# A change to a kernel

A Trainium2 kernel in Tile for eight cores. Each change is traced through the code before it is run; then its result is given, and at the end why.

## The inputs

From the reference program:

~~~python
kernel_name = 'mk_prb_d1_jaxref_r8_bf7ebf'
~~~

The reference program's inputs, by name, type and shape, before any split over the cores:

~~~text
L0_attn_x: bfloat16 [2, 1024, 256]
L0_attn_norm_w: bfloat16 [256]
L0_attn_norm_b: bfloat16 [256]
L0_attn_x_proj_w: bfloat16 [256, 256]
L0_attn_dt_proj_w: bfloat16 [256, 128]
L0_attn_dt_proj_b: bfloat16 [256]
L0_attn_A_log: bfloat16 [256, 64]
L0_attn_D_param: bfloat16 [256]
L0_attn_out_proj_w: bfloat16 [256, 256]
L0_ffn_gate_w: bfloat16 [64, 256]
L0_ffn_gate_bias: bfloat16 [64]
L0_ffn_w_up_shared: bfloat16 [256, 512]
L0_ffn_w_down_shared: bfloat16 [512, 256]
L0_ffn_w1_experts: bfloat16 [64, 256, 128]
L0_ffn_w2_experts: bfloat16 [64, 128, 256]
~~~

## The kernel

This version passes the check below. Lines that stand in the diff are not repeated here, as marked.

~~~python
# ... lines 1 to 3 stand in the diff
dt = mybir.dt
ALU = mybir.AluOpType
AF = mybir.ActivationFunctionType
BF = dt.bfloat16
F32 = dt.float32
QUARTER = ("core_b", "hbm")
def input_shard_spec():
    return {
        "L0_attn_x": ("core_a", None, None),
        "L0_attn_dt_proj_w": (QUARTER, None),
        "L0_attn_dt_proj_b": (QUARTER,),
# ... lines 15 to 70 stand in the diff
        G.affine_select(out=ident[:], in_=ones[:], pattern=[[-1, 128]], compare_op=ALU.is_equal,
                        fill=0.0, base=0, channel_multiplier=1)
# ... lines 73 to 277 stand in the diff
            gs = tl("gs", [128, 2, 8], F32)
            V.tensor_add(out=gs[:].rearrange("p a b -> p (a b)"), in0=m8[:, :, 0], in1=m8[:, :, 1])
            g8 = tl("g8", [128, 2, 8], F32)
            t8 = tl("t8", [128, 2, 8], F32)
            mk = tl("mk", [128, 2, 8], F32)
            ms = tl("ms", [128, 2, 64], F32)
            for t in range(2):
                V.max(out=g8[:, t, :], in_=gs[:, t, :])
            V.tensor_tensor(out=mk[:], in0=gs[:], in1=g8[:, :, 3:4].to_broadcast([128, 2, 8]), op=ALU.is_ge)
            V.tensor_scalar(out=mk[:], in0=mk[:], scalar1=1.0, scalar2=1e30, op0=ALU.subtract, op1=ALU.mult)
            for t in range(2):
                V.tensor_add(out=ms[:, t, :].rearrange("p (a b) -> p a b", b=8),
                             in0=sb[:, t, :].rearrange("p (a b) -> p a b", b=8),
                             in1=mk[:, t, :].unsqueeze(2).to_broadcast([128, 8, 8]))
                V.max(out=t8[:, t, :], in_=ms[:, t, :])
            V.tensor_tensor(out=ms[:], in0=ms[:], in1=t8[:, :, 5:6].to_broadcast([128, 2, 64]), op=ALU.is_ge)
            V.tensor_mul(out=ms[:], in0=ms[:], in1=sc[:])
            sm = tl("ssum", [128, 2], F32)
# ... lines 296 to 302 stand in the diff
            wps = bank([64, 256], BF)
# ... lines 304 to 326 stand in the diff
            incs = {}
            def send(i, yb):
                j0, j1 = sends[i]
# ... lines 330 to 421 stand in the diff
~~~

## The check

Each version is built for the chip and then run in the instruction-level simulator with its race detector on. The run must end, and the outputs must be finite and agree with the reference within bounds. A version can fail by a data race, a semaphore race, a deadlock, NaN or inf, wrong values, a read of memory that it has not written, or a refusal by the build. The simulator fills memory that was never written with NaN and refuses most reads of bytes that still belong to an earlier tile. Tile gives a tile its slot at its first write; tiles of one tag take their slots in the order in which the code first writes them, while other ready work may be reordered; a deadlock over slots is found when the kernel is built.

## Change 1, to the kernel above

~~~diff
--- before.py
+++ after.py
@@ -1,3 +1,4 @@
+import ml_dtypes
 import numpy as np
 import concourse.bass as bass
 from concourse import mybir
@@ -15,56 +16,47 @@
         "L0_attn_A_log": (QUARTER, None),
     }
 def kernel(tc, ins, outs):
+    with tc.manual_schedule():
+        _body(tc, ins, outs)
+def _body(tc, ins, outs):
     nc = tc.nc
     V, S, G, T, SY = nc.vector, nc.scalar, nc.gpsimd, nc.tensor, nc.sync
     ins = {n: t[tuple(slice(None) for _ in t.shape)] for n, t in ins.items()}
     out = outs[0][:, :, :]
     NJ, GJ = 32, 4
-    NPE = 3
+    NH = 4
     EPS = 1e-5
-    S.preload_act_table_set("natural_log_exp_and_others")
     scr_u = nc.dram_tensor("scr_u", [64, 1024], BF)[:, :]
     scr_w = nc.dram_tensor("scr_w", [64, 256], BF)[:, :]
-    eye = nc.inline_tensor(np.eye(256, dtype=np.float32), name="eye256")[:, :]
+    eye = nc.inline_tensor(np.eye(256).astype(ml_dtypes.bfloat16), name="eye256")[:, :]
     with tc.sbuf_pool(name="c", bufs=1) as P, tc.psum_pool(name="ps", bufs=1) as PS:
         def tl(name, shape, d=F32, **kw):
             return P.tile(shape, d, name=name, **kw)
-        def bank(shape, d=F32):
-            return PS.tile(shape, d, name="hp", bufs=2)
-        def two_banks(p=128):
-            return PS.tile([p, 1024], F32, name="dtp", bufs=2)
+        def bank(shape, d=F32, tag="hp"):
+            return PS.tile(shape, d, name=tag, bufs=2 if tag == "hp" else 1)
+        def two_banks():
+            return PS.tile([128, 1024], F32, name="dtp", bufs=2)
         xs = tl("xs", [128, 10, 256], BF)
         x_in = ins["L0_attn_x"]
-        for h in range(2):
+        def load_x(h):
             SY.dma_start(out=xs[:, h * 4 : h * 4 + 4, :],
                          in_=x_in[0, h * 512 : (h + 1) * 512, :].rearrange("(t p) d -> p t d", p=128))
+        load_x(0)
         xpw = tl("xpw", [128, 2, 256], BF)
         S.dma_start(out=xpw[:], in_=ins["L0_attn_x_proj_w"].rearrange("(a p) d -> p a d", p=128))
         dtw = tl("dtw", [64, 128], BF)
-        S.dma_start(out=dtw[:], in_=ins["L0_attn_dt_proj_w"])
+        SY.dma_start(out=dtw[:], in_=ins["L0_attn_dt_proj_w"])
         vec = tl("vec", [128, 3, 2], BF)
-        for i, nm in enumerate(("L0_attn_norm_w", "L0_attn_norm_b", "L0_attn_D_param")):
+        for i, nm in enumerate(("L0_attn_norm_w", "L0_attn_norm_b")):
             S.dma_start(out=vec[:, i, :], in_=ins[nm].rearrange("(p k) -> p k", k=2))
-        dtb = tl("dtb", [64, 1], BF)
-        S.dma_start(out=dtb[:], in_=ins["L0_attn_dt_proj_b"].unsqueeze(1))
-        alog = tl("alog", [64, 64], BF)
-        S.dma_start(out=alog[:], in_=ins["L0_attn_A_log"])
+        S.preload_act_table_set("natural_log_exp_and_others")
+        load_x(1)
         pid = SY.partition_id()
         q = pid % 4
-        seqf = tl("seqf", [128, 2, 64], F32)
-        SY.dma_start(out=seqf[:], in_=eye[:, bass.ds(q * 64, 64)].rearrange("(p k) m -> p k m", k=2))
+        seq = tl("seq", [128, 2, 64], BF)
+        SY.dma_start(out=seq[:], in_=eye[:, bass.ds(q * 64, 64)].rearrange("(p k) m -> p k m", k=2))
         SY.dma_start(out=xs[:, 8:10, :],
                      in_=x_in[0, bass.ds(q * 256, 256), :].rearrange("(t p) d -> p t d", p=128))
-        gw = tl("gw", [64, 256], BF)
-        SY.dma_start(out=gw[:], in_=ins["L0_ffn_gate_w"])
-        gb = tl("gb", [128, 64], BF)
-        SY.dma_start(out=gb[:], in_=ins["L0_ffn_gate_bias"].unsqueeze(0).to_broadcast([128, 64]))
-        wo = tl("wo", [128, 2, 256], BF)
-        SY.dma_start(out=wo[:], in_=ins["L0_attn_out_proj_w"].rearrange("(a p) d -> p a d", p=128))
-        wup = tl("wup", [128, 2, 512], BF)
-        SY.dma_start(out=wup[:], in_=ins["L0_ffn_w_up_shared"].rearrange("(p k) i -> p k i", k=2))
-        wdn = tl("wdn", [128, 4, 256], BF)
-        SY.dma_start(out=wdn[:], in_=ins["L0_ffn_w_down_shared"].rearrange("(b p) d -> p b d", p=128))
         ones = tl("ones", [128, 128], BF)
         G.memset(ones[:], 1.0)
         ident = tl("ident", [128, 128], BF)
@@ -73,205 +65,225 @@
         lneps = tl("lneps", [128, 2])
         G.memset(lneps[:, 0:1], EPS * EPS)
         G.memset(lneps[:, 1:2], EPS)
-        sel = tl("sel", [64, 32, 2, 64], BF)
+        dtb = tl("dtb", [128, 1], BF)
+        for hb in range(2):
+            G.dma_start(out=dtb[hb * 64 : hb * 64 + 64], in_=ins["L0_attn_dt_proj_b"].unsqueeze(1))
+        alog = tl("alog", [64, 64], BF)
+        G.dma_start(out=alog[:], in_=ins["L0_attn_A_log"])
+        ident2 = tl("ident2", [128, 64], BF)
+        G.tensor_add(out=ident2[:], in0=ident[:, 0:64], in1=ident[:, 64:128])
+        sel = tl("sel", [128, 32, 2, 64], BF)
         for dh in range(2):
             G.tensor_copy(out=sel[:, :, dh, :],
-                          in_=ident[0:64, dh * 32 : dh * 32 + 32].unsqueeze(2).to_broadcast([64, 32, 64]))
-        seq = tl("seq", [128, 2, 64], BF)
-        G.tensor_copy(out=seq[:], in_=seqf[:])
-        Wc = tl("Wc", [128, 64 * 128], BF)
-        G.memset(Wc[:].bitcast(F32), 0.0)
-        identf = tl("identf", [128, 128], F32)
-        G.tensor_copy(out=identf[:], in_=ident[:])
+                          in_=ident2[:, dh * 32 : dh * 32 + 32].unsqueeze(2).to_broadcast([128, 32, 64]))
         vecf = tl("vecf", [128, 3, 2])
-        V.tensor_copy(out=vecf[:], in_=vec[:])
-        dtbf = tl("dtbf", [64, 1])
-        V.tensor_copy(out=dtbf[:], in_=dtb[:])
-        ps = bank([128, 64], BF)
-        T.transpose(ps[:], dtw[:], ident[0:64, 0:64])
-        dtwT = tl("dtwT", [128, 64], BF)
-        V.tensor_copy(out=dtwT[:], in_=ps[:])
-        GT = tl("GT", [128, 2, 64], BF)
-        ps = bank([128, 2, 64])
-        for k in range(2):
-            T.matmul(ps[:, k, :], lhsT=xpw[:, 0, k::2], rhs=dtwT[:], start=True, stop=True)
-        V.tensor_copy(out=GT[:], in_=ps[:])
-        xpB = tl("xpB", [128, 2, 2, 64], BF)
-        xpC = tl("xpC", [128, 2, 2, 64], BF)
-        ps = bank([128, 2, 128], BF)
-        for k in range(2):
-            T.transpose(ps[:, k, :], xpw[:, 1, k::2], ident[:])
-        for d2 in range(2):
-            V.tensor_copy(out=xpB[:, :, d2, :], in_=ps[:, :, 0:64])
-            S.activation(xpC[:, :, d2, :], ps[:, :, 64:128], AF.Copy)
+        G.tensor_copy(out=vecf[:, 0:2], in_=vec[:, 0:2])
+        dtbf = tl("dtbf", [128, 1])
+        G.tensor_copy(out=dtbf[:], in_=dtb[:])
         alogd = tl("alogd", [64, 2, 64], BF)
         G.tensor_copy(out=alogd[:], in_=alog[:].unsqueeze(1).to_broadcast([64, 2, 64]))
-        ps = bank([128, 64])
-        T.matmul(ps[:], lhsT=alogd[:].rearrange("p a b -> p (a b)"), rhs=ident[0:64, 0:64], start=True, stop=True)
-        Asc = tl("Asc", [128, 32])
-        S.activation(Asc[0:64, :], ps[0:64, 0:32], AF.Exp)
-        S.activation(Asc[64:128, :], ps[64:128, 32:64], AF.Exp)
-        G.tensor_scalar_mul(out=Asc[:], in0=Asc[:], scalar1=-1.0)
         st = tl("st", [128, 10, 6])
         mv = tl("mv", [128, 10, 2])
         rr = tl("rr", [128, 8])
         r1 = tl("r1", [128, 2])
         Brep = tl("Brep", [128, 1024], BF)
-        dth = tl("dth", [64, 1024], BF)
-        uT = tl("uT", [64, 1024], BF)
+        dth = tl("dth", [128, 2, 256], BF)
+        uT = tl("uT", [128, 2, 256], BF)
         xhat = tl("hg", [128, 4, 1024], BF, bufs=3)
         xhat = xhat[:].rearrange("p a b -> p (a b)")[:, 0:2048].rearrange("p (t d) -> p t d", d=256)
         xnT = tl("hg", [128, 4, 1024], BF, bufs=3)
-        zps = two_banks(64)
-        zc = tl("dA", [128, 1024], F32, bufs=3)
-        for h in range(2):
-            sl = slice(h * 512, (h + 1) * 512)
-            for t in range(h * 4, h * 4 + 4):
-                V.bn_stats(out=st[:, t, :], in_=xs[:, t, :])
-                V.bn_aggr(out=mv[:, t, :], in_=st[:, t, :])
+        dtwT = tl("dtwT", [128, 64], BF)
+        GT = tl("GT", [128, 2, 64], BF)
+        xpB = tl("xpB", [128, 2, 2, 64], BF)
+        xpC = tl("xpC", [128, 2, 2, 64], BF)
+        Asc = tl("Asc", [128, 32])
+        def stats(t):
+            V.bn_stats(out=st[:, t, :], in_=xs[:, t, :])
+            V.bn_aggr(out=mv[:, t, :], in_=st[:, t, :])
+        def rstd(h):
             rh = rr[:, h * 4 : h * 4 + 4]
             S.activation(rh, mv[:, h * 4 : h * 4 + 4, 1], AF.Ln, scale=1.0 + EPS, bias=lneps[:, 0:1])
             S.activation(rh, rh, AF.Exp, scale=-0.5)
-            for t in range(h * 4, h * 4 + 4):
-                V.tensor_scalar(out=xhat[:, t, :], in0=xs[:, t, :], scalar1=mv[:, t, 0:1], scalar2=rr[:, t : t + 1],
-                                op0=ALU.subtract, op1=ALU.mult)
+        def normal(t):
+            V.tensor_scalar(out=xhat[:, t, :], in0=xs[:, t, :], scalar1=mv[:, t, 0:1], scalar2=rr[:, t : t + 1],
+                            op0=ALU.subtract, op1=ALU.mult)
+        def xpose(h):
+            pss = [bank([128, 512], BF) for _ in range(2)]
+            for t in range(4):
+                for k in range(2):
+                    T.transpose(pss[k][:, t * 128 : (t + 1) * 128], xhat[:, h * 4 + t, k::2], ident[:])
+            return pss
+        def xn_act(h, ps):
+            S.activation(xnT[:, 0, h * 512 : h * 512 + 512], ps[:], AF.Identity, scale=vecf[:, 0, 0:1], bias=vecf[:, 1, 0:1])
+        def xn_dve(h, ps):
+            V.tensor_scalar(out=xnT[:, 1, h * 512 : h * 512 + 512], in0=ps[:], scalar1=vecf[:, 0, 1:2],
+                            scalar2=vecf[:, 1, 1:2], op0=ALU.mult, op1=ALU.add)
+        def halves_mm(tag, w, h):
+            ps = bank([128, 256], tag=tag)
+            for hb in range(2):
+                c0 = h * 512 + hb * 256
+                for k in range(2):
+                    T.matmul(ps[hb * 64 : hb * 64 + 64, :], lhsT=w[:, k, :], rhs=xnT[:, k, c0 : c0 + 256],
+                             start=k == 0, stop=k == 1)
+            return ps
+        zcs = {}
+        def sp_clip(h, zps):
+            zc = zcs[h] = tl("zc", [128, 256], F32, bufs=2)
+            V.tensor_scalar(out=zc[:], in0=zps[:], scalar1=dtbf[:, 0:1], scalar2=30.0, op0=ALU.add, op1=ALU.min)
+        def sp_act(h):
+            zc = zcs[h]
+            S.activation(zc[:], zc[:], AF.Exp)
+            S.activation(zc[:], zc[:], AF.Ln, bias=1.0)
+        def sp_max(h, zps):
+            V.scalar_tensor_tensor(out=dth[:, h, :], in0=zps[:], scalar=dtbf[:, 0:1], in1=zcs[h][:],
+                                   op0=ALU.add, op1=ALU.max)
+        def make_u(h, xqp):
+            V.tensor_mul(out=uT[:, h, :], in0=xqp[:], in1=dth[:, h, :])
+            for hb in range(2):
+                c0 = h * 512 + hb * 256
+                SY.dma_start(out=scr_u[:, c0 : c0 + 256], in_=uT[hb * 64 : hb * 64 + 64, h, :])
+        def b_mm(h):
+            bps = bank([128, 512])
             for k in range(2):
-                ps = bank([128, 512], BF)
-                for t in range(4):
-                    T.transpose(ps[:, t * 128 : (t + 1) * 128], xhat[:, h * 4 + t, k::2], ident[:])
-                if k == 0:
-                    S.activation(xnT[:, k, sl], ps[:], AF.Identity, scale=vecf[:, 0, k : k + 1], bias=vecf[:, 1, k : k + 1])
-                else:
-                    V.tensor_scalar(out=xnT[:, k, sl], in0=ps[:], scalar1=vecf[:, 0, k : k + 1],
-                                    scalar2=vecf[:, 1, k : k + 1], op0=ALU.mult, op1=ALU.add)
-            for k in range(2):
-                T.matmul(zps[:, sl], lhsT=GT[:, k, :], rhs=xnT[:, k, sl], start=k == 0, stop=k == 1)
-            V.tensor_scalar(out=zc[0:64, sl], in0=zps[:, sl], scalar1=dtbf[:, 0:1], scalar2=30.0, op0=ALU.add, op1=ALU.min)
-            S.activation(zc[0:64, sl], zc[0:64, sl], AF.Exp)
-            S.activation(zc[0:64, sl], zc[0:64, sl], AF.Ln, bias=1.0)
-            V.scalar_tensor_tensor(out=dth[:, sl], in0=zps[:, sl], scalar=dtbf[:, 0:1], in1=zc[0:64, sl],
-                                   op0=ALU.add, op1=ALU.max)
-            xqp = PS.tile([64, 512], F32, name="yp", bufs=1)
-            for k in range(2):
-                T.matmul(xqp[:], lhsT=seq[:, k, :], rhs=xnT[:, k, sl], start=k == 0, stop=k == 1)
-            V.tensor_mul(out=uT[:, sl], in0=xqp[:], in1=dth[:, sl])
-            SY.dma_start(out=scr_u[:, sl], in_=uT[:, sl])
-            bps = PS.tile([128, 512], F32, name="acc", bufs=1)
-            for k in range(2):
-                T.matmul(bps[:], lhsT=xpB[:, k].rearrange("p a b -> p (a b)"), rhs=xnT[:, k, sl], start=k == 0, stop=k == 1)
-            S.activation(Brep[:, sl], bps[:], AF.Copy)
-        zb = tl("zb", [128, 512], BF)
-        yall = tl("yall", [128, 8, 32, 16], BF)
-        zall = tl("zall", [128, 8, 512], BF)
-        xn1T = tl("xn1T", [128, 2, 256], BF)
-        WoTp = tl("WoTp", [128, 2, 256], BF)
-        WoTD = tl("WoTD", [128, 2, 256], BF)
-        w1s, w2s, wbs, ubs = {}, {}, {}, {}
-        def load_wbc(c):
-            w = wbs[c] = tl("wbc", [128, 16, 256], BF, bufs=2)
-            SY.dma_start(out=w[:], in_=scr_w[c * 16 : c * 16 + 16, :].unsqueeze(0).to_broadcast([128, 16, 256]))
-        def load_experts(c):
-            sl = slice(c * 8, c * 8 + 8)
-            w1 = w1s[c] = tl("w1", [128, 8, 256], BF, bufs=3)
-            w2 = w2s[c] = tl("w2", [128, 8, 256], BF, bufs=3)
-            SY.dma_start(out=w1[:], in_=ins["L0_ffn_w1_experts"][sl].rearrange("e (p k) i -> p e (k i)", k=2))
-            SY.dma_start(out=w2[:], in_=ins["L0_ffn_w2_experts"][sl].rearrange("e p d -> p e d"))
-        def load_u(c):
-            ub = ubs[c] = tl("ub", [128, 4, 1024], BF, bufs=3)
+                T.matmul(bps[:], lhsT=xpB[:, k].rearrange("p a b -> p (a b)"), rhs=xnT[:, k, h * 512 : h * 512 + 512],
+                         start=k == 0, stop=k == 1)
+            return bps
+        def b_act(h, bps):
+            S.activation(Brep[:, h * 512 : h * 512 + 512], bps[:], AF.Copy)
+        ubs = {}
+        def new_u(c):
+            ubs[c] = tl("ub", [128, 4, 1024], BF, bufs=3)
+        def load_u(c, sl=slice(0, 1024)):
+            n = sl.stop - sl.start
             for dh in range(2):
-                SY.dma_start(out=ub[dh * 64 : dh * 64 + 64],
-                             in_=scr_u[dh * 32 + c * 4 : dh * 32 + c * 4 + 4, :].unsqueeze(0).to_broadcast([64, 4, 1024]))
-        def spread(src, j):
+                SY.dma_start(out=ubs[c][dh * 64 : dh * 64 + 64, :, sl],
+                             in_=scr_u[dh * 32 + c * 4 : dh * 32 + c * 4 + 4, sl].unsqueeze(0).to_broadcast([64, 4, n]))
+        def spread(ps, src, j, h):
+            for hb in range(2):
+                T.matmul(ps[:, hb * 256 : hb * 256 + 256],
+                         lhsT=sel[hb * 64 : hb * 64 + 64, j].rearrange("p a b -> p (a b)"),
+                         rhs=src[hb * 64 : hb * 64 + 64, h, :], start=True, stop=True)
+        dAs, dbs, pu = {}, {}, {}
+        def half_front(j, h, on_pe):
+            ps = two_banks()
+            spread(ps[:, 0:512], dth, j, h)
+            if on_pe:
+                spread(ps[:, 512:1024], uT, j, h)
+                pu[j, h] = ps
+            dA = dAs[j, h] = tl("dA", [128, 1024], F32, bufs=4)
+            S.activation(dA[:, 0:512], ps[:, 0:512], AF.Exp, scale=Asc[:, j : j + 1])
+        def half_db(j, h):
+            db = dbs[j, h] = tl("dbx", [128, 1024], BF, bufs=4)
+            sl = slice(h * 512, h * 512 + 512)
+            if (j, h) in pu:
+                V.tensor_mul(out=db[:, 0:512], in0=pu[j, h][:, 512:1024], in1=Brep[:, sl])
+            else:
+                G.tensor_mul(out=db[:, 0:512], in0=ubs[j // 4][:, j % 4, sl], in1=Brep[:, sl])
+        def half_scan(j, h, hg):
+            V.tensor_tensor_scan(out=hg[:, j % GJ, h * 512 : h * 512 + 512], data0=dAs[j, h][:, 0:512],
+                                 data1=dbs[j, h][:, 0:512], initial=hg[:, j % GJ, 511:512] if h else 0.0,
+                                 op0=ALU.mult, op1=ALU.add)
+        def front(j):
             ps = two_banks()
             for h in range(2):
-                T.matmul(ps[:, h * 512 : (h + 1) * 512], lhsT=sel[:, j].rearrange("p a b -> p (a b)"),
-                         rhs=src[:, h * 512 : (h + 1) * 512], start=True, stop=True)
-            return ps
-        def ssm_tile(j, hg):
-            ps = spread(dth, j)
-            dA = tl("dA", [128, 1024], F32, bufs=3)
+                spread(ps[:, h * 512 : h * 512 + 512], dth, j, h)
+            dA = dAs[j] = tl("dA", [128, 1024], F32, bufs=4)
             S.activation(dA[:], ps[:], AF.Exp, scale=Asc[:, j : j + 1])
-            dbx = tl("dbx", [128, 1024], BF, bufs=4)
-            if j < NPE:
-                ps = spread(uT, j)
-                V.tensor_mul(out=dbx[:], in0=ps[:], in1=Brep[:])
-            else:
-                G.tensor_mul(out=dbx[:], in0=ubs[j // 4][:, j % 4, :], in1=Brep[:])
-            V.tensor_tensor_scan(out=hg[:, j % GJ, :], data0=dA[:], data1=dbx[:], initial=0.0,
+            db = dbs[j] = tl("dbx", [128, 1024], BF, bufs=4)
+            G.tensor_mul(out=db[:], in0=ubs[j // 4][:, j % 4, :], in1=Brep[:])
+        def scan(j, hg):
+            V.tensor_tensor_scan(out=hg[:, j % GJ, :], data0=dAs[j][:], data1=dbs[j][:], initial=0.0,
                                  op0=ALU.mult, op1=ALU.add)
-        state = {"first": True}
-        def accumulate(lhsT, rhs, last):
-            for t in range(2):
-                T.matmul(acc[:, t, :], lhsT=lhsT(t), rhs=rhs, start=state["first"] and t == 0, stop=last,
-                         skip_group_check=True)
-            state["first"] = False
-        def expert_pair(e0, on_pool):
-            hp = bank([128, 2, 256])
-            for i in range(2):
-                for k in range(2):
-                    if e0 < 64:
-                        lw = w1s[e0 // 8][:, e0 % 8 + i, k * 128 : (k + 1) * 128]
-                    else:
-                        lw = wup[:, k, (e0 - 64 + i) * 128 : (e0 - 63 + i) * 128]
-                    T.matmul(hp[:, i, :], lhsT=lw, rhs=xn1T[:, k, :], start=k == 0, stop=k == 1)
-            r = tl("r", [128, 2, 256], BF, bufs=3)
-            S.activation(r[:], hp[:], AF.Relu)
-            s = tl("s", [128, 2, 256], BF, bufs=3)
-            S.activation(s[:], r[:], AF.Square)
-            a = s
-            if e0 < 64:
-                a = tl("a", [128, 2, 256], BF, bufs=3)
-                (G if on_pool else V).tensor_mul(out=a[:], in0=s[:], in1=wbs[e0 // 16][:, e0 % 16 : e0 % 16 + 2, :])
-            for i in range(2):
-                rhs = w2s[e0 // 8][:, e0 % 8 + i, :] if e0 < 64 else wdn[:, e0 - 64 + i, :]
-                accumulate(lambda t: a[:, i, t * 128 : (t + 1) * 128], rhs, False)
-        def y_group(hg, yb, slot):
-            yp = PS.tile([128, 64], F32, name="yp", bufs=1)
-            for r in range(64):
-                T.matmul(yp[:].rearrange("p (a b) -> p a b", b=16), lhsT=Wc[:, r * 128 : (r + 1) * 128],
-                         rhs=hg[:, :, r::64], start=r == 0, stop=r == 63)
-            S.activation(yb[:, slot * 64 : slot * 64 + 64], yp[:], AF.Copy)
-        def c_weights():
-            cps = bank([128, 64])
-            for k in range(2):
-                T.matmul(cps[:], lhsT=xpC[:, k].rearrange("p a b -> p (a b)"), rhs=xnT[:, k, 0:64],
-                         start=k == 0, stop=k == 1)
-            V.tensor_copy(out=Wc[0:64, 0:8192:130], in_=cps[0:64, :])
-            V.tensor_copy(out=Wc[64:128, 1:8192:130], in_=cps[64:128, :])
-        def router():
-            for t in (8, 9):
-                V.bn_stats(out=st[:, t, :], in_=xs[:, t, :])
-                V.bn_aggr(out=mv[:, t, :], in_=st[:, t, :])
+        ps = bank([128, 64], BF, tag="yp")
+        T.transpose(ps[:], dtw[:], ident[0:64, 0:64])
+        S.activation(dtwT[:], ps[:], AF.Copy)
+        gps = bank([128, 2, 64], tag="acc")
+        for k in range(2):
+            T.matmul(gps[:, k, :], lhsT=xpw[:, 0, k::2], rhs=dtwT[:], start=True, stop=True)
+        S.activation(GT[:], gps[:], AF.Copy)
+        pbc = bank([128, 2, 128], BF, tag="yp")
+        for k in range(2):
+            T.transpose(pbc[:, k, :], xpw[:, 1, k::2], ident[:])
+        for t in range(4):
+            stats(t)
+        rstd(0)
+        stats(4)
+        stats(5)
+        for t in range(4):
+            normal(t)
+        S.activation(xpB[:], pbc[:, :, 0:64].unsqueeze(2).to_broadcast([128, 2, 2, 64]), AF.Copy)
+        xps = xpose(0)
+        xn_act(0, xps[0])
+        xn_dve(0, xps[1])
+        zps0 = halves_mm("acc", GT, 0)
+        sp_clip(0, zps0)
+        stats(6)
+        stats(7)
+        sp_act(0)
+        S.activation(xpC[:], pbc[:, :, 64:128].unsqueeze(2).to_broadcast([128, 2, 2, 64]), AF.Copy)
+        xqp0 = halves_mm("yp", seq, 0)
+        bps0 = b_mm(0)
+        aps = bank([128, 64])
+        T.matmul(aps[:], lhsT=alogd[:].rearrange("p a b -> p (a b)"), rhs=ident[0:64, 0:64], start=True, stop=True)
+        S.activation(Asc[0:64, :], aps[0:64, 0:32], AF.Exp)
+        S.activation(Asc[64:128, :], aps[64:128, 32:64], AF.Exp)
+        G.tensor_scalar_mul(out=Asc[:], in0=Asc[:], scalar1=-1.0)
+        sp_max(0, zps0)
+        make_u(0, xqp0)
+        new_u(0)
+        load_u(0, slice(0, 512))
+        b_act(0, bps0)
+        rstd(1)
+        gw = tl("gw", [64, 256], BF)
+        SY.dma_start(out=gw[:], in_=ins["L0_ffn_gate_w"])
+        gb = tl("gb", [128, 64], BF)
+        SY.dma_start(out=gb[:], in_=ins["L0_ffn_gate_bias"].unsqueeze(0).to_broadcast([128, 64]))
+        wo = tl("wo", [128, 2, 256], BF)
+        SY.dma_start(out=wo[:], in_=ins["L0_attn_out_proj_w"].rearrange("(a p) d -> p a d", p=128))
+        SY.dma_start(out=vec[:, 2, :], in_=ins["L0_attn_D_param"].rearrange("(p k) -> p k", k=2))
+        wup = tl("wup", [128, 2, 512], BF)
+        SY.dma_start(out=wup[:], in_=ins["L0_ffn_w_up_shared"].rearrange("(p k) i -> p k i", k=2))
+        wdn = tl("wdn", [128, 4, 256], BF)
+        SY.dma_start(out=wdn[:], in_=ins["L0_ffn_w_down_shared"].rearrange("(b p) d -> p b d", p=128))
+        identf = tl("identf", [128, 128], F32)
+        G.tensor_copy(out=identf[:], in_=ident[:])
+        Wc = tl("Wc", [128, 64 * 128], BF)
+        G.memset(Wc[:].bitcast(F32), 0.0)
+        xn1T = tl("xn1T", [128, 2, 256], BF)
+        xn1 = tl("xn1", [128, 2, 256], F32)
+        xn1Tf = tl("xn1Tf", [128, 2, 256], F32)
+        gwT = tl("gwT", [128, 2, 64], F32)
+        sc = tl("sc", [128, 2, 64], F32)
+        sb = tl("sb", [128, 2, 64], F32)
+        m8 = tl("m8", [128, 16, 8], F32)
+        rw = tl("rw", [128, 2, 64], BF)
+        def router_a():
             S.activation(r1[:], mv[:, 8:10, 1], AF.Ln, bias=lneps[:, 1:2])
             S.activation(r1[:], r1[:], AF.Exp, scale=-0.5)
-            xn1 = tl("xn1", [128, 2, 256], F32)
             for t in range(2):
                 V.tensor_scalar(out=xn1[:, t, :], in0=xs[:, 8 + t, :], scalar1=mv[:, 8 + t, 0:1],
                                 scalar2=r1[:, t : t + 1], op0=ALU.subtract, op1=ALU.mult)
-            xn1Tf = tl("xn1Tf", [128, 2, 256], F32)
+        def router_b():
+            ps = bank([128, 128], BF)
+            for k in range(2):
+                T.transpose(ps[:, k * 64 : (k + 1) * 64], gw[:, k::2], ident[0:64, 0:64])
+            S.activation(gwT[:].rearrange("p a b -> p (a b)"), ps[:], AF.Copy)
             for k in range(2):
                 ps = bank([128, 256])
                 for t in range(2):
                     T.transpose(ps[:, t * 128 : (t + 1) * 128], xn1[:, t, k::2], identf[:])
-                V.tensor_copy(out=xn1Tf[:, k, :], in_=ps[:])
-                S.activation(xn1T[:, k, :], ps[:], AF.Copy)
-            gwT = tl("gwT", [128, 2, 64], F32)
-            ps = bank([128, 128], BF)
-            for k in range(2):
-                T.transpose(ps[:, k * 64 : (k + 1) * 64], gw[:, k::2], ident[0:64, 0:64])
-            V.tensor_copy(out=gwT[:].rearrange("p a b -> p (a b)"), in_=ps[:])
+                S.activation(xn1Tf[:, k, :], ps[:], AF.Copy)
+            G.tensor_copy(out=xn1T[:], in_=xn1Tf[:])
             lps = bank([128, 2, 64])
             for t in range(2):
                 for k in range(2):
                     T.matmul(lps[:, t, :], lhsT=xn1Tf[:, k, t * 128 : (t + 1) * 128], rhs=gwT[:, k, :],
                              start=k == 0, stop=k == 1)
-            sc = tl("sc", [128, 2, 64], F32)
-            sb = tl("sb", [128, 2, 64], F32)
             S.activation(sc[:], lps[:], AF.Exp, scale=-1.0)
             S.activation(sc[:], sc[:], AF.Ln, bias=1.0)
             S.activation(sc[:], sc[:], AF.Exp, scale=-1.0)
+        def router_c():
             V.tensor_add(out=sb[:], in0=sc[:], in1=gb[:].unsqueeze(1).to_broadcast([128, 2, 64]))
-            m8 = tl("m8", [128, 16, 8], F32)
             for t in range(2):
                 for g in range(8):
                     V.max(out=m8[:, t * 8 + g, :], in_=sb[:, t, g * 8 : g * 8 + 8])
@@ -296,7 +308,6 @@
             V.reduce_sum(out=sm[:], in_=ms[:], axis=mybir.AxisListType.X)
             V.tensor_scalar_add(out=sm[:], in0=sm[:], scalar1=1e-20)
             V.reciprocal(out=sm[:], in_=sm[:])
-            rw = tl("rw", [128, 2, 64], BF)
             for t in range(2):
                 V.tensor_scalar(out=rw[:, t, :], in0=ms[:, t, :], scalar1=sm[:, t : t + 1], scalar2=2.5,
                                 op0=ALU.mult, op1=ALU.mult)
@@ -304,23 +315,130 @@
             for t in range(2):
                 T.transpose(wps[:, t * 128 : (t + 1) * 128], rw[:, t, :], ident[:])
             wT = tl("wT", [64, 256], BF)
-            V.tensor_copy(out=wT[:], in_=wps[:])
+            S.activation(wT[:], wps[:], AF.Copy)
             SY.dma_start(out=scr_w, in_=wT[:])
+        def c_weights():
+            cps = bank([128, 64])
+            for k in range(2):
+                T.matmul(cps[:], lhsT=xpC[:, k].rearrange("p a b -> p (a b)"), rhs=xnT[:, k, 0:64],
+                         start=k == 0, stop=k == 1)
+            S.activation(Wc[0:64, 0:8192:130], cps[0:64, :], AF.Copy)
+            S.activation(Wc[64:128, 1:8192:130], cps[64:128, :], AF.Copy)
+        hg = tl("hg", [128, GJ, 1024], BF, bufs=3)
+        half_front(0, 0, True)
+        for t in range(4, 8):
+            normal(t)
+        half_db(0, 0)
+        half_scan(0, 0, hg)
+        xps = xpose(1)
+        xn_act(1, xps[0])
+        half_front(1, 0, True)
+        xn_dve(1, xps[1])
+        half_db(1, 0)
+        half_scan(1, 0, hg)
+        zps1 = halves_mm("acc", GT, 1)
+        sp_clip(1, zps1)
+        sp_act(1)
+        xqp1 = halves_mm("yp", seq, 1)
+        bps1 = b_mm(1)
+        half_front(2, 0, False)
+        half_db(2, 0)
+        stats(8)
+        sp_max(1, zps1)
+        make_u(1, xqp1)
+        load_u(0, slice(512, 1024))
+        b_act(1, bps1)
+        half_scan(2, 0, hg)
+        stats(9)
+        half_front(3, 0, False)
+        half_db(3, 0)
+        router_a()
+        half_front(0, 1, True)
+        half_scan(3, 0, hg)
+        half_db(0, 1)
+        half_scan(0, 1, hg)
+        router_b()
+        half_front(1, 1, False)
+        half_db(1, 1)
+        half_scan(1, 1, hg)
+        router_c()
+        half_front(2, 1, False)
+        half_db(2, 1)
+        new_u(1)
+        load_u(1)
+        new_u(2)
+        load_u(2)
+        zb = tl("zb", [128, 512], BF)
+        yall = tl("yall", [128, 8, 32, 16], BF)
+        zall = tl("zall", [128, 8, 512], BF)
+        WoTp = tl("WoTp", [128, 2, 256], BF)
+        WoTD = tl("WoTD", [128, 2, 256], BF)
+        w1s, w2s, wbs = {}, {}, {}
+        def load_wbc(c):
+            w = wbs[c] = tl("wbc", [128, 16, 256], BF, bufs=2)
+            SY.dma_start(out=w[:], in_=scr_w[c * 16 : c * 16 + 16, :].unsqueeze(0).to_broadcast([128, 16, 256]))
+        def load_experts(c):
+            sl = slice(c * 8, c * 8 + 8)
+            w1 = w1s[c] = tl("w1", [128, 8, 256], BF, bufs=3)
+            w2 = w2s[c] = tl("w2", [128, 8, 256], BF, bufs=3)
+            SY.dma_start(out=w1[:], in_=ins["L0_ffn_w1_experts"][sl].rearrange("e (p k) i -> p e (k i)", k=2))
+            SY.dma_start(out=w2[:], in_=ins["L0_ffn_w2_experts"][sl].rearrange("e p d -> p e d"))
+        state = {"first": True}
+        def accumulate(lhsT, rhs, last):
+            for t in range(2):
+                T.matmul(acc[:, t, :], lhsT=lhsT(t), rhs=rhs, start=state["first"] and t == 0, stop=last,
+                         skip_group_check=True)
+            state["first"] = False
+        ss = {}
+        def pair_up(e0):
+            hp = bank([128, 2, 256])
+            for i in range(2):
+                for k in range(2):
+                    if e0 < 64:
+                        lw = w1s[e0 // 8][:, e0 % 8 + i, k * 128 : (k + 1) * 128]
+                    else:
+                        lw = wup[:, k, (e0 - 64 + i) * 128 : (e0 - 63 + i) * 128]
+                    T.matmul(hp[:, i, :], lhsT=lw, rhs=xn1T[:, k, :], start=k == 0, stop=k == 1)
+            r = tl("r", [128, 2, 256], BF, bufs=2)
+            S.activation(r[:], hp[:], AF.Relu)
+            s = ss[e0] = tl("s", [128, 2, 256], BF, bufs=3)
+            S.activation(s[:], r[:], AF.Square)
+        def pair_down(e0, on_pool):
+            a = s = ss[e0]
+            if e0 < 64:
+                a = tl("a", [128, 2, 256], BF, bufs=3)
+                (G if on_pool else V).tensor_mul(out=a[:], in0=s[:], in1=wbs[e0 // 16][:, e0 % 16 : e0 % 16 + 2, :])
+            for i in range(2):
+                rhs = w2s[e0 // 8][:, e0 % 8 + i, :] if e0 < 64 else wdn[:, e0 - 64 + i, :]
+                accumulate(lambda t: a[:, i, t * 128 : (t + 1) * 128], rhs, False)
+            if e0 < 64 and e0 % 8 == 6 and e0 // 8 + 3 < 8:
+                load_experts(e0 // 8 + 3)
+            if e0 < 64 and e0 % 16 == 14 and e0 // 16 + 2 < 4:
+                load_wbc(e0 // 16 + 2)
+        def y_part(yp, hg, r0, r1):
+            for r in range(r0, r1):
+                T.matmul(yp[:].rearrange("p (a b) -> p a b", b=16), lhsT=Wc[:, r * 128 : (r + 1) * 128],
+                         rhs=hg[:, :, r::64], start=r == 0, stop=r == 63, skip_group_check=True)
         def out_weights():
+            G.tensor_copy(out=vecf[:, 2], in_=vec[:, 2])
+            wop = tl("wop", [128, 2, 256], BF)
+            for a in range(2):
+                G.tensor_copy(out=wop[:, a, :].rearrange("p (h q j) -> p h q j", h=2, q=4),
+                              in_=wo[:, a, :].rearrange("p (q h j) -> p h q j", q=4, h=2))
             for k in range(2):
                 ps = bank([128, 2, 128], BF)
                 for a in range(2):
                     T.transpose(ps[:, a, :], wo[:, a, k::2], ident[:])
                 S.activation(WoTD[:, k, :], ps[:].rearrange("p a b -> p (a b)"), AF.Copy, scale=vecf[:, 2, k : k + 1])
-            wop = tl("wop", [128, 2, 256], BF)
-            for a in range(2):
-                S.activation(wop[:, a, :].rearrange("p (h q j) -> p h q j", h=2, q=4),
-                             wo[:, a, :].rearrange("p (q h j) -> p h q j", q=4, h=2), AF.Copy)
             for dh in range(2):
                 ps = bank([128, 2, 128], BF)
                 for a in range(2):
                     T.transpose(ps[:, a, :], wop[:, a, dh * 128 : dh * 128 + 128], ident[:])
                 S.activation(WoTp[:, dh, :], ps[:].rearrange("p a b -> p (a b)"), AF.Copy)
+        load_wbc(0)
+        for c in range(3):
+            load_experts(c)
+        load_wbc(1)
         sends = [(0, 8), (8, 16), (16, 24), (24, 28), (28, 32)]
         NS = len(sends)
         with tc.collective(replica_groups=[list(range(8))], shared_outs=[yall[:], zall[:]], sems=NS + 1) as cc:
@@ -330,92 +448,116 @@
                 incs[i] = cc.remote_dma_broadcast_einops(
                     yall[:, :, j0:j1, :].rearrange("p r j k -> p r (j k)"), yb[:, 0 : (j1 - j0) * 16],
                     remote_sem=cc.sems[i], repeat="R p c -> S p R c")
-            load_u(0)
-            load_u(1)
-            load_u(2)
-            load_experts(0)
-            load_experts(1)
+            half_front(3, 1, False)
+            half_db(3, 1)
+            half_scan(2, 1, hg)
+            c_weights()
+            out_weights()
+            front(4)
+            half_scan(3, 1, hg)
+            front(5)
+            acc = PS.tile([128, 2, 256], F32, name="acc", bufs=1)
+            for k in range(2):
+                accumulate(lambda t: xn1T[:, k, t * 128 : (t + 1) * 128], WoTD[:, k, :], False)
             pairs = [64, 66] + list(range(0, 64, 2))
-            pi = 0
-            hg = None
+            NP = len(pairs)
+            up = down = 0
+            yq = []
             yb = None
             waiting = []
-            acc = None
-            for j in range(NJ):
+            yq.append([hg, 0, 0, None])
+            def y_work(n):
+                nonlocal yb
+                while n > 0 and yq:
+                    it = yq[0]
+                    if it[2] == 0:
+                        it[3] = PS.tile([128, 64], F32, name="yp", bufs=1)
+                    m = min(n, 64 - it[2])
+                    y_part(it[3], it[0], it[2], it[2] + m)
+                    it[2] += m
+                    n -= m
+                    if it[2] == 64:
+                        g = it[1]
+                        i = next(i for i, (a, b) in enumerate(sends) if a <= g * GJ < b)
+                        if sends[i][0] == g * GJ:
+                            yb = tl("yb", [128, 128], BF, bufs=2)
+                        o = (g * GJ - sends[i][0]) * 16
+                        S.activation(yb[:, o : o + 64], it[3][:], AF.Copy)
+                        if sends[i][1] == (g + 1) * GJ:
+                            waiting.append((i, yb))
+                        yq.pop(0)
+            for j in range(NH, NJ):
                 if j % GJ == 0:
                     hg = tl("hg", [128, GJ, 1024], BF, bufs=3)
-                ssm_tile(j, hg)
-                if j == 1:
-                    router()
-                    c_weights()
-                    load_wbc(0)
-                    load_experts(2)
-                if j == 2:
-                    out_weights()
-                    acc = PS.tile([128, 2, 256], F32, name="acc", bufs=1)
-                    for k in range(2):
-                        accumulate(lambda t: xn1T[:, k, t * 128 : (t + 1) * 128], WoTD[:, k, :], False)
-                if j % 4 == 3:
-                    c = j // 4
-                    if c + 3 < 8:
-                        load_u(c + 3)
-                        load_experts(c + 3)
-                    if c % 2 == 0 and c < 6:
-                        load_wbc(c // 2 + 1)
-                if j >= 3:
-                    for _ in range(2 if j % 4 == 3 and j < 28 else 1):
-                        if pi < len(pairs):
-                            expert_pair(pairs[pi], pi % 8 in (2, 5, 7))
-                            pi += 1
-                while waiting and waiting[0][0] <= j:
-                    send(*waiting.pop(0)[1:])
+                if j + 2 < NJ:
+                    front(j + 2)
+                    if (j + 2) % 4 == 3 and (j + 2) // 4 + 2 < 8:
+                        c = (j + 2) // 4 + 2
+                        new_u(c)
+                        load_u(c)
+                scan(j, hg)
+                while waiting:
+                    send(*waiting.pop(0))
+                want = min(NP, -(-(j - NH + 1) * NP // 26))
+                while up < want:
+                    pair_up(pairs[up])
+                    up += 1
+                    if up >= 2:
+                        pair_down(pairs[down], down % 8 in (2, 5, 7))
+                        down += 1
+                if up == NP and down < NP:
+                    pair_down(pairs[down], False)
+                    down += 1
+                    V.tensor_add(out=zb[:], in0=acc[:].rearrange("p a b -> p (a b)"),
+                                 in1=xs[:, 8:10, :].rearrange("p a b -> p (a b)"))
+                    incz = cc.remote_dma_broadcast_einops(zall[:], zb[:], remote_sem=cc.sems[NS], repeat="R p c -> S p R c")
+                y_work(32)
                 if j % GJ == GJ - 1:
-                    if any(j0 == j - GJ + 1 for j0, _ in sends):
-                        yb = tl("yb", [128, 128], BF, bufs=2)
-                        j0 = j - GJ + 1
-                    y_group(hg, yb, (j - GJ + 1 - j0) // GJ)
-                    if (j0, j + 1) in sends:
-                        waiting.append((j + 3, sends.index((j0, j + 1)), yb))
-            while pi < len(pairs):
-                expert_pair(pairs[pi], False)
-                pi += 1
-            V.tensor_add(out=zb[:], in0=acc[:].rearrange("p a b -> p (a b)"),
-                         in1=xs[:, 8:10, :].rearrange("p a b -> p (a b)"))
-            incz = cc.remote_dma_broadcast_einops(zall[:], zb[:], remote_sem=cc.sems[NS], repeat="R p c -> S p R c")
-            for w in waiting:
-                send(*w[1:])
+                    yq.append([hg, j // GJ, 0, None])
+            while yq:
+                y_work(64)
+                while waiting:
+                    send(*waiting.pop(0))
             for _ in range(16):
                 wps = PS.tile([128, 512], F32, name="acc", bufs=1)
                 T.matmul(wps[:], lhsT=ident[:], rhs=hg[:, 3, 0:512], start=True, stop=True)
             for i in range(NS):
                 cc.wait_inc(cc.sems[i], incs[i], acquire=[yall[:]])
             cc.wait_inc(cc.sems[NS], incz, acquire=[zall[:]])
-        for b in range(2):
-            yT = tl("yT", [128, 2, 16, 64], BF, bufs=2)
-            for hk in range(2):
-                tp = bank([128, 8, 64, 2], BF)
-                for k in range(8):
-                    T.transpose(tp[:, k].rearrange("p r d -> p (r d)"),
-                                yall[:, b * 4 : b * 4 + 4, :, hk * 8 + k].rearrange("p q j -> p (q j)"), ident[:])
-                V.tensor_copy(out=yT[:, 0, hk * 8 : hk * 8 + 8, :], in_=tp[:, :, :, 0])
-                S.activation(yT[:, 1, hk * 8 : hk * 8 + 8, :], tp[:, :, :, 1], AF.Copy)
-            for t4 in range(2):
-                op = two_banks()
-                op = op[:].rearrange("p (t d) -> p t d", d=256)
-                ob = tl("ob", [128, 4, 256], BF, bufs=2)
-                for i in range(4):
-                    tt = t4 * 4 + i
-                    if i >= 2:
-                        T.matmul(op[:, i, :], lhsT=ident[:], rhs=zall[:, b * 4 + tt // 2, (tt % 2) * 256 : (tt % 2) * 256 + 256],
-                                 start=True, stop=False)
-                    for dh in range(2):
-                        T.matmul(op[:, i, :], lhsT=yT[:, dh, tt * 2 : tt * 2 + 2, :].rearrange("p a b -> p (a b)"),
-                                 rhs=WoTp[:, dh, :], start=i < 2 and dh == 0, stop=dh == 1)
-                r = b * 4 + t4 * 2
-                V.tensor_add(out=ob[:, 0:2, :], in0=op[:, 0:2, :],
-                             in1=zall[:, r, :].rearrange("p (t d) -> p t d", d=256))
-                S.activation(ob[:, 2:4, :], op[:, 2:4, :], AF.Copy)
-                for h in range(2):
-                    t0 = t4 * 512 + h * 256
-                    SY.dma_start(out=out[b, t0 : t0 + 256, :].rearrange("(i p) d -> p i d", p=128),
-                                 in_=ob[:, h * 2 : h * 2 + 2, :])
+        yTs = {}
+        def tail_front(c):
+            b, hk = c // 2, c % 2
+            yT = yTs[c] = tl("yT", [128, 2, 8, 64], BF, bufs=2)
+            tp = bank([128, 8, 64, 2], BF)
+            for k in range(8):
+                T.transpose(tp[:, k].rearrange("p r d -> p (r d)"),
+                            yall[:, b * 4 : b * 4 + 4, :, hk * 8 + k].rearrange("p q j -> p (q j)"), ident[:])
+            V.tensor_copy(out=yT[:, 0], in_=tp[:, :, :, 0])
+            S.activation(yT[:, 1], tp[:, :, :, 1], AF.Copy)
+        def tail_back(c):
+            b, t4 = c // 2, c % 2
+            yT = yTs[c]
+            op = two_banks()
+            op = op[:].rearrange("p (t d) -> p t d", d=256)
+            ob = tl("ob", [128, 4, 256], BF, bufs=2)
+            for i in range(4):
+                tt = t4 * 4 + i
+                if i >= 2:
+                    T.matmul(op[:, i, :], lhsT=ident[:], rhs=zall[:, b * 4 + tt // 2, (tt % 2) * 256 : (tt % 2) * 256 + 256],
+                             start=True, stop=False)
+                for dh in range(2):
+                    T.matmul(op[:, i, :], lhsT=yT[:, dh, i * 2 : i * 2 + 2, :].rearrange("p a b -> p (a b)"),
+                             rhs=WoTp[:, dh, :], start=i < 2 and dh == 0, stop=dh == 1)
+            r = b * 4 + t4 * 2
+            V.tensor_add(out=ob[:, 0:2, :], in0=op[:, 0:2, :],
+                         in1=zall[:, r, :].rearrange("p (t d) -> p t d", d=256))
+            S.activation(ob[:, 2:4, :], op[:, 2:4, :], AF.Copy)
+            for h in range(2):
+                t0 = t4 * 512 + h * 256
+                SY.dma_start(out=out[b, t0 : t0 + 256, :].rearrange("(i p) d -> p i d", p=128),
+                             in_=ob[:, h * 2 : h * 2 + 2, :])
+        tail_front(0)
+        for c in range(4):
+            if c + 1 < 4:
+                tail_front(c + 1)
+            tail_back(c)
~~~

### Trace

**Step 1. Hunks in order.**
- Head: `ml_dtypes` import. `kernel` wraps `_body` in `tc.manual_schedule()`.
- Set-up: `eye` becomes bf16 and lands directly in `seq`. `bank` gains a tag (`hp` 2 slots, `yp`/`acc` 1). `dtb`, `dth`, `uT`, `sel` move to 128 partitions, with time in two 64-partition halves.
- Front: `halves_mm`, `spread` in four matmuls, `half_front/half_db/half_scan`, `zc` with 2 slots, `dA` with 4.
- Router: split into a, b, c; several copies move to ScalarE or Pool.
- Main loop: starts at `NH = 4`, fronts run two ahead, `pair_up/pair_down`, and a `y_work` queue.
- Tail: `tail_front/tail_back`, `yT` per quarter.

**Step 2. PSUM space.** `dtp` is [128,1024] fp32, two banks, times 2 = 4. `hp` 2, `yp` 1, `acc` 1. The total is 8 of 8 banks, so it fits.

**Step 3. Can a one-slot tag lock under written order?**
- `yp`: the `dtw` transpose is read by `S.activation(dtwT...)` before `pbc`. `pbc` is read last by the `xpC` activation, which stands before `xqp0 = halves_mm("yp", seq, 0)`. `xqp0` is read in `make_u(0, xqp0)`, before `xqp1`.
- `acc`: `gps` ends at `GT`; `zps0` ends at `sp_max(0, zps0)`, before `zps1`; `zps1` ends at `sp_max(1, zps1)`, before the accumulator.
- `hp`: `xpose(0)` takes both slots, freed by `xn_act` and `xn_dve`. `bps0` and `aps` are read before `xpose(1)`.

Every reader that frees a slot precedes the next first write, so these orders cannot form a cycle.

**Step 4. `dA`, `dbx`, `dtp`, `hg`, `ub`.**
- `dA` takes (0,0), (1,0), (2,0), (3,0). The fifth, (0,1), needs scan (0,0), already written. The eighth, (3,1), needs `half_scan(3, 0, hg)`, which stands earlier. `front(4)` needs scan (0,1) and `front(5)` scan (1,1), both earlier. In the loop, `front(6)` needs (2,1), scanned before it. `dbx` follows the same order.
- The third `dtp`, in `half_front(2,0)`, needs `half_db(0,0)`, done earlier.
- `hg`: j=4 reuses `xhat`, last read in `xpose(1)`. j=8 reuses `xnT`, last read in `c_weights()`. j=12 reuses the first `hg`, whose 64 y matmuls run at j=4 and j=5 (32 each).
- `ub`: the fourth is made at j=5 (j+2=7, c=3) and needs ub 0, last read by `half_db(3, 1)`. The last is c=7 at j=21.

No lock here.

**Step 5. Are u slices written before their reads?** `half_db(2,0)` reads `ubs[0][:, 2, 0:512]`, loaded by `load_u(0, slice(0, 512))` after `make_u(0)`. `half_db(1,1)` reads columns 512:1024, loaded after `make_u(1)`. `pu` holds (0,0), (1,0), (0,1) only, exactly the calls with `True`. `vecf[:, 2]` is written by `G.tensor_copy(out=vecf[:, 2], in_=vec[:, 2])` before its use as a scale.

**Step 6. Values of `sel`.** `ident2` adds both column halves of the identity, so partition p has its one at p % 64. `sel[p, j, dh, :]` is one where p % 64 = dh*32 + j. Hence rows 0-63 select row dh*32+j of the first 256 columns, and rows 64-127 the same row of the second. `halves_mm` fills partitions hb*64 from `c0 = h*512 + hb*256`, so the layout matches.

**Step 7. Accumulation in `halves_mm`.** Both halves use one bank, with outputs at partitions 0-63 and 64-127. Each starts its own group over its own quadrants, and a `first_mm` clear is per bank and quadrant. Contraction is over all 128 rows, so these are column tiles with disjoint partitions; that sharing is allowed.

**Step 8. The matmuls in `spread`.** The lines are `T.matmul(ps[:, hb * 256 : hb * 256 + 256], lhsT=sel[hb * 64 : hb * 64 + 64, j]..., rhs=src[hb * 64 : hb * 64 + 64, h, :], start=True, stop=True)`.

For `half_front(0, 0, True)`, `ps[:, 0:512]` is one bank, 2048 bytes. Trip hb=0 has operands at partitions 0-63, hence array rows 0-63, and writes columns 0:256 on all 128 partitions. Trip hb=1 has operands at 64-127, rows 64-127, and writes columns 256:512 of the same bank on the same 128 partitions.

The question is whether queue order suffices. The Trainium skill's TensorE page has a matmul's row position follow its operands' start partition, and matmuls on distinct row groups run concurrently, starting about 4 ns apart. Its PSUM page says different row tiles cannot access one bank at the same time, that software must synchronise them, and that two such writes to one bank and quadrant were measured to raise the collision error at 4 or more fp32 columns, disjoint columns giving no safety between colliding engines. Here each matmul streams 256 columns.

**Step 9. Does something separate the two?** They are adjacent iterations of `for hb in range(2)` on one queue, into one PSUM tile, with no reader between. Tile gives two TensorE writes queue order only. `tc.manual_schedule()` fixes order and adds no wait that the printed lines show. The old `spread` used `sel` with 64 partitions starting at 0 for both calls, each into its own bank, so it had one row position. The fault is new, and recurs in `front(j)` for every j up to 31.

**Step 10. Scan chaining.** `half_scan(j, 1, hg)` takes `initial=hg[:, j % GJ, 511:512]`, a bf16 [128,1] pointer. VectorE reads such a scalar at its own dtype; the write is an earlier tracked scan. It costs one bf16 rounding per row.

**Step 11. Operands and engines.** Pool reads only SBUF in the new lines (`ident2`, `Asc`, `xn1T`, `wop`). VectorE takes one PSUM input each in `make_u`, `sp_max` and `half_db`.

**Step 12. Pair and send counts.** `want` at j=4 is ceil(34/26)=2, so two ups and one down. At j=29 it is 34, leaving `down` at 33; the following `if` makes it 34 and defines `incz` once. `load_experts(c+3)` follows the last reads of chunk c in `pair_down`; `load_wbc(2)` follows pair 14. Groups 1, 3, 5, 6, 7 complete sends 0 to 4; the final `while yq` flushes the last.

**Step 13. Tail.** `yT` for c=1 takes slot two, and c=2 waits for `tail_back(0)`, written earlier. Index i*2 equals tt*2 − t4*8. This closes.

**Step 14. Weighing.** Slots, initialisation and values hold up. The remaining fault is the pair of unsynchronised row tiles in one bank, met first in `half_front(0, 0, True)` and repeated in every spread. It is expected to be reported as a PSUM bank conflict. The uncertainty is whether the race detector watches two TensorE writes against each other; if it does not, the arithmetic would come out right and the version would pass.

Verdict before the run: it fails with a data race (chance of passing: 42 in 100).

### Result

The version failed with a data race.

~~~text
concourse.bass_interp.WorkerRaceCondition: Worker process crashed during simulation: 1 (exit code 1), 2 (exit code 1), 3 (exit code 1), 4 (exit code 1), 5 (exit code 1), 6 (exit code 1), 7 (exit code 1), 8 (exit code 1)
Worker 1 raised bass_rust.PsumBankConflict: PSUM bank conflict (core 0): PE WRITE(dtp_257) and the earlier PE WRITE(dtp_257) both use PSUM bank 4, partitions 0-31, and nothing orders them: the earlier instruction is PE instruction #50 and engine PE is only synchronized with PE instructions through #34. PSUM collision: two Tensor Engine matmuls from different row tiles (stationary operands at SBUF partitions 0 and 64, tiling mode 64x128) write the same PSUM bank quadrant (partitions 0-127 and 0-127) without ordering. The PE array runs different row tiles of one tiling mode concurrently; on trn2 [cut]
Prior Instruction I-258 :  PE Matmult wait:S[DVE_88]>=23 out=[dt.float32@dtp_257_set:[[1024, 128], [1, 256]]] in=[dt.bfloat16@dth_146_set:[[512, 64], [1, 256]], dt.bfloat16@sel_132_set:[[4096, 64], [1, 128]]] start_tensor_calc=True stop_tensor_calc=True tile_size=(64, 128) tile_position=(0, 0) ldweights=False  layer=timed_kernel
Current Instruction I-259 :  PE Matmult out=[dt.float32@dtp_257_set+256:[[1024, 128], [1, 256]]] in=[dt.bfloat16@dth_146_set+32768:[[512, 64], [1, 256]], dt.bfloat16@sel_132_set+262144:[[4096, 64], [1, 128]]] start_tensor_calc=True stop_tensor_calc=True tile_size=(64, 128) tile_position=(64, 0) ldweights=False  layer=timed_kernel
Prior Instruction Traceback:
File "kernel.py", line 20, in kernel
_body(tc, ins, outs)
File "kernel.py", line 328, in _body
half_front(0, 0, True)
File "kernel.py", line 169, in half_front
spread(ps[:, 0:512], dth, j, h)
File "kernel.py", line 16
~~~

## Trying a fix

Steps 8 and 9 found it: I-258 and I-259 are the two `hb` trips of `spread` in `half_front(0, 0, True)`, row positions 0 and 64, both in PSUM bank 4. A bank per row position, in every caller, removes the shared bank without extra SBUF.

~~~diff
--- before.py
+++ after.py
@@ -159,7 +159,7 @@
                 SY.dma_start(out=ubs[c][dh * 64 : dh * 64 + 64, :, sl],
                              in_=scr_u[dh * 32 + c * 4 : dh * 32 + c * 4 + 4, sl].unsqueeze(0).to_broadcast([64, 4, n]))
-        def spread(ps, src, j, h):
+        def spread(ps, src, j, h, o):
             for hb in range(2):
-                T.matmul(ps[:, hb * 256 : hb * 256 + 256],
+                T.matmul(ps[:, hb * 512 + o : hb * 512 + o + 256],
                          lhsT=sel[hb * 64 : hb * 64 + 64, j].rearrange("p a b -> p (a b)"),
                          rhs=src[hb * 64 : hb * 64 + 64, h, :], start=True, stop=True)
@@ -167,15 +167,18 @@
         def half_front(j, h, on_pe):
             ps = two_banks()
-            spread(ps[:, 0:512], dth, j, h)
+            spread(ps, dth, j, h, 0)
             if on_pe:
-                spread(ps[:, 512:1024], uT, j, h)
+                spread(ps, uT, j, h, 256)
                 pu[j, h] = ps
             dA = dAs[j, h] = tl("dA", [128, 1024], F32, bufs=4)
-            S.activation(dA[:, 0:512], ps[:, 0:512], AF.Exp, scale=Asc[:, j : j + 1])
+            S.activation(dA[:, 0:512].rearrange("p (b c) -> p b c", b=2),
+                         ps[:].rearrange("p (b c) -> p b c", b=2)[:, :, 0:256], AF.Exp, scale=Asc[:, j : j + 1])
         def half_db(j, h):
             db = dbs[j, h] = tl("dbx", [128, 1024], BF, bufs=4)
             sl = slice(h * 512, h * 512 + 512)
             if (j, h) in pu:
-                V.tensor_mul(out=db[:, 0:512], in0=pu[j, h][:, 512:1024], in1=Brep[:, sl])
+                V.tensor_mul(out=db[:, 0:512].rearrange("p (b c) -> p b c", b=2),
+                             in0=pu[j, h][:].rearrange("p (b c) -> p b c", b=2)[:, :, 256:512],
+                             in1=Brep[:, sl].rearrange("p (b c) -> p b c", b=2))
             else:
                 G.tensor_mul(out=db[:, 0:512], in0=ubs[j // 4][:, j % 4, sl], in1=Brep[:, sl])
@@ -187,7 +190,8 @@
             ps = two_banks()
             for h in range(2):
-                spread(ps[:, h * 512 : h * 512 + 512], dth, j, h)
+                spread(ps, dth, j, h, h * 256)
             dA = dAs[j] = tl("dA", [128, 1024], F32, bufs=4)
-            S.activation(dA[:], ps[:], AF.Exp, scale=Asc[:, j : j + 1])
+            S.activation(dA[:].rearrange("p (h b c) -> p h b c", h=2, b=2),
+                         ps[:].rearrange("p (b h c) -> p h b c", b=2, h=2), AF.Exp, scale=Asc[:, j : j + 1])
             db = dbs[j] = tl("dbx", [128, 1024], BF, bufs=4)
             G.tensor_mul(out=db[:], in0=ubs[j // 4][:, j % 4, :], in1=Brep[:])
~~~

Each `dtp` bank now receives only one row position from `spread`, also when its slot is reused, and the rearranged reads restore time order in `dA` and `dbx`. Tile counts and memory totals stay as they were. `dth` and `uT` results now share banks, so the exponential and the product on VectorE rely on Tile's bank ordering. The remaining risk is a second fault in the large rewrite that the early stop hid. Chance of passing: 77 in 100.

The patched version passed the check.

The run confirms that no two row tiles meet in a bank without ordering and that the rearranged reads keep the values; the patched version was not run on a chip. The patch cures the fault. It gives up an overlap where `on_pe` is true, for (0,0), (1,0) and (0,1): the exponential and the VectorE product now read the same two banks, so they take turns. The hunk in `front` was not tested alone.

## Why change 1 failed

The deciding rule stands in the message and on the Trainium skill's PSUM page: matmuls of different row tiles of one tiling mode run concurrently and may not access one bank quadrant together. Before the change, one row position for every call kept these lines safe.

The skill page reports error 1004 on trn2 for such pairs at 4 or more columns, so a chip would be expected to raise it too (this kernel: not run).

The trace in hindsight. The forecast before change 1 was run was right, by the right cause. Steps 8 and 9 decided it. The result settles step 14's doubt: the checker does compare two PE writes. The patched version's pass bears out the rest of that step, that slots, initialisation and values hold up.

One detail is false. Step 1 has "`spread` in four matmuls", but one call issues two; `front` reaches four for a tile by calling it twice.

Step 12 recounts correctly: ceil(26 * 34 / 26) = 34 at j = 29, with `down` at 33 and then 34. Step 9 rests on `tc.manual_schedule()` adding no wait, which the message confirms for this pair.

To carry over. When a change lays data out in partition halves so that matmul operands start at different partition groups, check that matmuls of different row tiles that can run together write different PSUM banks; disjoint columns and queue order do not separate them.
